# A change to a kernel

A Trainium2 kernel in raw Bass. Each change is traced through the code before it is run; then its result is given, and at the end why.

## The inputs

From the reference program:

~~~python
kernel_name = 'mk_gnn_preln_d4_gnn_r16_3c1c4b'
~~~

The reference program's inputs, by name, type and shape:

~~~text
x: float32 [3125, 128]
src: int32 [100000]
dst: int32 [100000]
edge_type_16: int32 [100000]
edge_weight: float32 [100000]
L0_gnn_W1: float32 [128, 128]
L0_gnn_a_src1: float32 [4, 32]
L0_gnn_a_dst1: float32 [4, 32]
L0_gnn_b1: float32 [128]
L0_gnn_W2: float32 [128, 128]
L0_gnn_a_src2: float32 [4, 32]
L0_gnn_a_dst2: float32 [4, 32]
L0_gnn_b2: float32 [128]
L1_gnn_weights: float32 [4, 128, 128]
L2_gnn_Wself1: float32 [128, 128]
L2_gnn_Wneigh1: float32 [128, 128]
L2_gnn_b1: float32 [128]
L2_gnn_Wself2: float32 [128, 128]
L2_gnn_Wneigh2: float32 [128, 128]
L2_gnn_b2: float32 [128]
L2_gnn_Wself3: float32 [128, 128]
L2_gnn_Wneigh3: float32 [128, 128]
L2_gnn_b3: float32 [128]
L2_gnn_Wskip1: float32 [128, 128]
L2_gnn_Wskip2: float32 [128, 128]
L2_gnn_g1: float32 [128]
L2_gnn_beta1: float32 [128]
L2_gnn_g2: float32 [128]
L2_gnn_beta2: float32 [128]
L2_gnn_g3: float32 [128]
L2_gnn_beta3: float32 [128]
L2_gnn_a1: float32 []
L2_gnn_a2: float32 []
L2_gnn_a3: float32 []
L3_gnn_edge_emb_W: float32 [16, 32]
L3_gnn_msg_W: float32 [128, 160]
L3_gnn_msg_b: float32 [128]
L3_gnn_upd_W: float32 [128, 128]
L3_gnn_upd_b: float32 [128]
L3_gnn_ln_g: float32 [128]
L3_gnn_ln_b: float32 [128]
~~~

## The kernel

This version passes the check below. Parts that the changes do not touch are left out, as marked.

~~~python
from contextlib import ExitStack
import concourse.bass as bass
from concourse import mybir
F32 = mybir.dt.float32
BF16 = mybir.dt.bfloat16
I32 = mybir.dt.int32
ALU = mybir.AluOpType
ACT = mybir.ActivationFunctionType
AX = mybir.AxisListType
N = 3125
D = 128
E = 100000
HEADS = 4
HC = D // HEADS
TYPES = 16
TYPE_ROWS = 96
TYPE_BITS = 8
TYPE_STEP = 256
TP = 128
NT = 25
CH = 7
CW = 448
NP = CH * CW
AQ = 4
AW = NP // AQ
AH = AW // 2
# ... lines 27 to 35 left out
ROUNDS = 120
GA, GB2, GH = 4, 8, 4
# ... lines 38 to 40 left out
PAIR = GA + GB2
RING = 3
# ... lines 43 to 86 left out
def turns(eng, first, last, per, body, order=None, ordered=0, after=None):
# ... lines 88 to 102 left out
def halves(eng, body):
    for t in (0, slice(1, NT - 1), NT - 1):
# ... lines 105 to 111 left out
def group(i, g):
    return slice(g * i, g * i + g) if isinstance(i, int) else bass.ds(i * g, g)
class EdgeSteps:
    def __init__(self, g, areas, dt, upto, ones, loaded, rows, eq_done, summed, targets, copied, added, border_added, carried):
        self.g, self.upto, self.ones = g, upto, ones
        self.loaded, self.rows, self.eq_done, self.summed = loaded, rows, eq_done, summed
# ... lines 118 to 134 left out
def graph_layers(nc, x, src, dst, etype, eweight, W1, as1, ad1, b1, W2, as2, ad2, b2, LW,
                 Wself1, Wneigh1, sb1, Wself2, Wneigh2, sb2, Wself3, Wneigh3, sb3, Wskip1, Wskip2,
                 g1, beta1, g2, beta2, g3, beta3, a1, a2, a3, embW, msgW, msgb, updW, updb, lng, lnb,
                 out):
    with ExitStack() as ctx:
# ... lines 140 to 142 left out
        def S(name):
            if name not in sems:
                sems[name] = ctx.enter_context(nc.semaphore(name))
            return sems[name]
# ... lines 147 to 153 left out
        table_d = nc.dram_tensor("message_table", [NP, D], F32).ap()
        turned_d = nc.dram_tensor("types_and_sources", [TURNED, TP], BF16).ap()
        part_d = nc.dram_tensor("paired_edges", [TP * RW2, 2], I32).ap()
        rows_d = nc.dram_tensor("logit_rows", [2 * HEADS, NT * TP], F32).ap()
        parts_d = nc.dram_tensor("logit_row_parts", [3, 2 * NT * TP], BF16).ap()
        rec_d = nc.dram_tensor("sorted_edges", [TP * NCH, 2], I32).ap()
        fm = sb("feature_major", [128, 9 * NP])
        def arr(k):
            return fm[:, k * NP:(k + 1) * NP]
        X, Dinv, H, Sf, Df, P0, P1, P2, P3 = (arr(k) for k in range(9))
# ... lines 164 to 169 left out
        NM = sb("node_major", [TP, NT, D])
        edges = sb("edges", [TP, 3, EC], I32)
# ... lines 172 to 182 left out
        def col(name):
            if name not in col_at:
                col_at[name] = len(col_at)
                assert len(col_at) <= 64
            return cols[:, col_at[name]:col_at[name] + 1]
        s8 = sb("s8", [TP, NT * HEADS])
        s2 = sb("s2", [TP, NT * HEADS])
        s1 = sb("s1", [TP, NT * HEADS])
        d1 = sb("d1", [TP, HEADS * NT])
        logit = [sb(f"logit_columns{k}", [TP, HEADS * NT]) for k in range(2)]
        loops = sb("loop_counts", [TS, 2, NT])
        selectors = sb("attention_columns", [128, 2 * HEADS])
# ... lines 195 to 200 stand in the diff
        hp = [tiles[:, 3 * NP + s * 256:3 * NP + (s + 1) * 256].rearrange("p (g n) -> p g n", g=2) for s in range(3)]
        den = sb("attention_sum", [128, AW])
        def accs(q):
            a = P2[:, 2 * AW:4 * AW] if q < 2 else fm[:, 3 * NP:3 * NP + 2 * AW]
            return a.rearrange("p (g n) -> p g n", g=2)
        rows = fm[0:TP, 3 * NP:7 * NP].rearrange("p (s k h n) -> p s k h n", s=2, k=2, h=HEADS)
        parts = [rows[:, s, 1, 0, :].bitcast(BF16).rearrange("p (h n) -> p h n", h=2) for s in range(2)]
# ... lines 208 to 233 left out
        idx = sb("target", [TP, 2, GB], I32)
        same = sb("same_key", [TP, 2, GB])
        wrec = sb("copies_then_records", [TP, 2 * NCH])
        rec = wrec[:, :].bitcast(I32).rearrange("p (c k) -> p c k", k=2)
# ... lines 238 to 241 left out
        place_slot = sb("place_slot", [TP, 2, GB], I32)
        rec_slot = sb("record_slot", [TP, 2, GB, 2], I32)
        totals, prefix, chunks, starts = (sb(f"bucket_{n}", [TP, NT]) for n in ("totals", "prefix", "chunks", "starts"))
        chunks_i = sb("bucket_chunks_i", [TP, NT], I32)
        tile_at = sb("tile_of_chunk", [1, NCH], I32)
        lane_row = sb("lane_row", [TP, TP])
# ... lines 248 to 267 left out
        pair_chunks_i = s2[0:COPIES, 0:NT].bitcast(I32)
# ... lines 269 to 271 left out
        part = P1[:, 0:2 * NB].bitcast(I32).rearrange("p (c k) -> p c k", k=2)
        lane = edge_words[:, 0:PAIR * ROUNDS].bitcast(F32).rearrange("p (i j) -> p i j", j=PAIR)
        offset_at = P0[0:1, 0:(ROUNDS + 1) * OFFSETS].bitcast(I32)
# ... lines 275 to 277 left out
        ring_words = PAIR * TP + GB2 * TP + PAIR * TP // 2
        def ring(s, first, n):
            return tiles[0:TP, s * ring_words + first:s * ring_words + first + n]
        hot = [ring(s, 0, PAIR * TP).rearrange("p (b n) -> p b n", n=TP) for s in range(RING)]
        src_hot = [ring(s, PAIR * TP, GB2 * TP).rearrange("p (b n) -> p b n", n=TP) for s in range(RING)]
        type_hot = [ring(s, (PAIR + GB2) * TP, PAIR * TP // 2)[0:TYPE_ROWS].bitcast(BF16).rearrange("p (b n) -> p b n", n=TP)
                    for s in range(RING)]
        msg = [Sf[:, s * GA * TP:(s + 1) * GA * TP].rearrange("p (b n) -> p b n", n=TP) for s in range(GATHERED)]
        pair_rows = [P2[:, s * GB2 * TP:(s + 1) * GB2 * TP].bitcast(BF16).rearrange("p (k n) -> p k n", k=2) for s in range(RING)]
        type_rows = [P3[0:TYPE_ROWS, s * GA * TP // 2:(s + 1) * GA * TP // 2].bitcast(BF16) for s in range(RING)]
        bent = [P3[:, (RING * GA // 2 + s * GH) * TP:(RING * GA // 2 + (s + 1) * GH) * TP].rearrange("p (b n) -> p b n", n=TP)
                for s in range(2)]
        type_sums = [H[:, s * GA * TP:(s + 1) * GA * TP] for s in range(RING)]
        type_rest, type_id = den[0:TYPE_ROWS, 512:640], den[0:TYPE_ROWS, 704:705]
        type_stack = den[0:TYPE_ROWS, 640:704].bitcast(BF16)
# ... lines 293 to 304 left out
        PS = ctx.enter_context(nc.psum_tensor("PS", [128, CH + 1, 512], F32))
        BIG, SM = PS[:, 0:CH, :], PS[:, CH, :]
        big = BIG[:, :, 0:CW]
# ... lines 308 to 317 left out
        kinks = [PS[:, 4 + 2 * h:6 + 2 * h, 0:AH] for h in range(2)]
# ... lines 319 to 324 left out
        def chunk(a, b):
            return a[:, b * CW:(b + 1) * CW]
# ... lines 327 to 340 left out
        asel, adel = mat("asel"), mat("adel")
        weT = sb("weT", [32, D])
        type_part = sb("type_part", [TYPE_ROWS, D])
# ... lines 344 to 356 left out
        def _(sp):
# ... lines 358 to 366 left out
            sp.dma_start(rec_d.rearrange("(p c) k -> p (c k)", p=TP), Dinv[:, 0:2 * NCH].bitcast(I32)).then_inc(S("records_cleared"), 16)
            sp.dma_start(part_d.rearrange("(p c) k -> p (c k)", p=TP), Dinv[:, 0:2 * RW2].bitcast(I32)).then_inc(S("records_cleared"), 16)
# ... lines 369 to 478 left out
            def load_types(i):
                sp.dma_start(type_rows[i % RING], turned_d[i * GA:(i + 1) * GA, :].rearrange("c p -> (c p)").unsqueeze(0)
                             .to_broadcast([TYPE_ROWS, GA * TP])).then_inc(S(f"types_in{i % RING}"), 16)
                sp.dma_start(pair_rows[i % RING], turned_d[NA:NA + 2 * NB, :].rearrange("(k c) p -> k c p", k=2)[:, i * GB2:(i + 1) * GB2, :].rearrange("k c p -> k (c p)").unsqueeze(0)
                             .to_broadcast([TP, 2, GB2 * TP])).then_inc(S(f"types_in{i % RING}"), 16)
# ... lines 484 to 492 left out
            for i in range(RING, ROUNDS):
                sp.wait_ge(S("hots_made"), i - RING + 1)
# ... lines 495 to 503 left out
        def _(pool):
# ... lines 505 to 574 left out
            nc.gpsimd.dma_start(wrec[:, :].bitcast(I32), rec_d.rearrange("(p c) k -> p (c k)", p=TP)).then_inc(S("records_loaded"), 16)
# ... lines 576 to 593 left out
            for i in range(ROUNDS):
                if i >= GATHERED:
                    pool.wait_ge(S("scattered"), i - GATHERED + 2)
                    pool.nop(nofuse=True)
                for a in range(GA):
                    nc.gpsimd.indirect_dma_start(
                        out=msg[i % GATHERED][:, a, :], out_offset=None, in_=table_d,
                        in_offset=bass.IndirectOffsetOnAxis(ap=rec[:, i * GA + a, 0:1], axis=0)).then_inc(S(f"gathered{i % GATHERED}"), 16)
        @block.tensor
        def _(pe):
            pe.nop().then_inc(S("tile_free"), 3)
            pe.nop().then_inc(S("hp_free"), 3)
            def mm(out_ap, lhsT, rhs, start=True, stop=True):
                return nc.tensor.matmul(out_ap, lhsT, rhs, start=start, stop=stop)
# ... lines 608 to 636 left out
            def key_rows(i, s, e, before=None):
# ... lines 638 to 643 left out
                last.then_inc(S(e.rows), 1)
# ... lines 645 to 684 left out
            def chunk_rows():
                pe.wait_ge(S("spare_inputs_made"), 2)
                mm(SM[0:COPIES, 400:401], row_upto, row_total).then_inc(S("spare_results_made"), 1)
                before_group("spare_results_read", 2, 1, 4)
            RANK_TILES = [t for t in range(12, NT) if t % 4 < 2]
            def rank_round(t, b):
# ... lines 691 to 696 left out
                mm(SM[:, 0:MC], picked[:, i, 0:1].to_broadcast([COPIES, TP]), base_parts, False, True).then_inc(S("spare_results_made"), 1)
# ... lines 698 to 730 left out
            def degree(t, u):
# ... lines 732 to 734 left out
                for b in half_banks[u]:
                    w = min(512, NP - b * 512)
                    last = mm(BIG[:, b, 0:w], ones_m[0:n, :], copy_out[u][0:n, b * 512 - HALF[u].start:b * 512 - HALF[u].start + w],
# ... lines 738 to 753 left out
            for layer in range(2):
                W = mat("W1") if layer == 0 else mat("W2")
                if layer == 0:
                    layer_norm(0)
                    pe.wait_ge(S("bucket_totals"), 1)
                    mm(SM[:, 448:448 + NT], upto[:, :], totals[:, :])
                    mm(SM[:, 480:480 + NT], ones_m, totals[:, :]).then_inc(S("bucket_sums"), 1)
# ... lines 761 to 767 left out
                for t in range(NT):
                    n = rows_of(t)
                    last = mm(SM[0:n, 2 * HEADS * t:2 * HEADS * (t + 1)], H[:, t * TP:t * TP + n], selectors[:, :])
# ... lines 771 to 792 left out
                for t in range(NT):
# ... lines 794 to 796 left out
                    for h in range(HEADS):
                        last = nc.tensor.transpose(BIG[0:n, t % CH, h * TP:(h + 1) * TP],
# ... lines 799 to 804 left out
                def add_row(m, t, h):
                    n = rows_of(t)
                    pe.wait_ge(S("kink_made"), t * 2 + (2 * NT * m + h + 1))
                    for u in range(2):
                        last = nc.tensor.matmul(kinks[h][0:n, u, :], ones_b[:, 0:n], parts[m % 2][:, h, u * AH:(u + 1) * AH],
                                                start=False, stop=True, skip_group_check=True)
                    last.then_inc(S("row_added"), 1)
                def attend(m, t, c, k, g):
# ... lines 813 to 819 left out
                    for u in range(2):
                        for e in range(2):
                            last = mm(acc[g][u][64 * e:64 * e + 64], hp[c % 3][0:n, g, 64 * e:64 * e + 64],
                                      U[c % 3][0:n, 2 * g + e, u * AH:(u + 1) * AH], first, stop)
                    if g:
                        last.then_inc(S("hp_free"), 1)
                    elif stop:
                        last.then_inc(S("pair_summed"), 1)
# ... lines 828 to 834 stand in the diff
                for h in range(2):
                    add_row(first_m, 0, h)
                for q in range(AQ):
                    m = first_m + q
                    def body(t, c, k):
                        last = isinstance(t, int) and t == NT - 1
# ... lines 841 to 850 left out
            def turn_parameters():
                for k in range(3):
                    mm(SM[:, 400 + k:401 + k], mean_m, col(f"sb{k + 1}"))
# ... lines 854 to 858 left out
            pe.wait_ge(S("w_copied"), 1)
            for k in range(3):
                aggregate(k)
            for b in range(CH):
                pe.wait_ge(S("krylov_last"), b + 1)
                for k in range(3):
                    mm(big[:, b, :], mat(f"LW{k}"), chunk(V[k], b), k == 0, False)
            pe.wait_ge(S("last_scaled"), 1)
            for b in range(CH):
                mm(big[:, b, :], mat("LW3"), chunk(P1, b), False, True).then_inc(S("lanczos_out"), 1)
            def type_products():
                pe.wait_ge(S("group_copied"), NG * 3)
                mm(SM[0:TYPE_ROWS, 0:D], embT, weT[:, :], True, False)
                mm(SM[0:TYPE_ROWS, 0:D], ones_m[0:1, 0:TYPE_ROWS], msgb_row[:, :], False, True).then_inc(S("types_made"), 1)
            layer_norm(2, type_products)
            pe.wait_ge(S("types_copied"), 1)
            for j in range(3):
                aggregate(3 + j)
                def variance(b):
                    pe.wait_ge(S("sage_square"), CH * j + b + 1)
                    mm(big[:, b, :], mean_m, chunk(P3, b)).then_inc(S("sage_var"), 1)
                for b in range(CH):
                    pe.wait_ge(S("sage_agg"), CH * j + b + 1)
                    mm(big[:, b, :], mat(f"Wself{j + 1}"), chunk(SIN[j], b), True, False)
                    mm(big[:, b, :], mat(f"Wneigh{j + 1}"), chunk(P0, b), False, True).then_inc(S("sage_out"), 1)
# ... lines 884 to 887 left out
                if j < 2:
                    for b in range(CH):
                        pe.wait_ge(S("sage_log"), CH * j + b + 1)
                        last = mm(big[:, b, :], mat(f"Wskip{j + 1}"), chunk(H, b), True, j == 0)
                        if j:
                            last = mm(big[:, b, :], ident, chunk(Sf, b), False, True)
                        last.then_inc(S("skip"), 1)
            layer_norm(6)
            pe.wait_ge(S("h3_ready"), 1)
            for t in range(NT):
                n = rows_of(t)
                last = mm(bigT[0:n, t, :], H[:, t * TP:t * TP + n], asel)
                if t % 4 == 3 or t == NT - 1:
                    last.then_inc(S("msg_x"), 1)
# ... lines 902 to 908 stand in the diff
            def scatter(messages, u, first, at):
                for c, to in enumerate(at):
                    last = nc.tensor.matmul(flat[:, bass.ds(to, TP)], messages[:, c, :], hot[u][:, first + c, :],
                                            start=False, stop=False, skip_group_check=True)
                return last
            def offsets(i, third):
# ... lines 915 to 919 left out
            def fill(u, half, at):
                for c in range(GH):
                    out_ap = SM[:, c * TP:(c + 1) * TP]
                    type_term(out_ap, u, GA + half * GH + c, False)
                    last = nc.tensor.matmul(out_ap, src_hot[u][:, half * GH + c, :], NMf[:, bass.ds(at[c], D)],
                                            start=False, stop=True, skip_group_check=True)
                last.then_inc(S("blocks_filled"), 1)
            def message_round(i, u, g, first):
                before, g_before = (u + RING - 1) % RING, (g + GATHERED - 1) % GATHERED
                at = offsets(i, 0)
                pe.wait_ge(S("hots_made"), i + 1)
                if not first:
                    pe.wait_ge(S("blocks_bent"), i * 3)
                for c in range(GA):
                    last = type_term(SM[:, c * TP:(c + 1) * TP], u, c, True)
                last.then_inc(S("blocks_filled"), 1)
                if not first:
                    scatter(bent[1], before, GA + GH, at[0:4])
# ... lines 938 to 945 left out
                scatter(bent[0], u, GA, offsets(i, 2)).then_inc(S("scattered"), 1)
            for u in range(GATHERED):
                message_round(u, u % RING, u, u == 0)
            with pe.Fori(1, ROUNDS // GATHERED) as i:
                for u in range(GATHERED):
                    message_round(i * GATHERED + u, u % RING, u, False)
            at, more = offsets(ROUNDS, 0), offsets(ROUNDS, 1)
            pe.wait_ge(S("blocks_bent"), 3 * ROUNDS)
            scatter(bent[1], RING - 1, GA + GH, at[0:4])
            pe.wait_ge(S("messages_made"), ROUNDS)
            scatter(msg[GATHERED - 1], RING - 1, 0, more[0:4]).then_inc(S("scattered"), 1)
            product([(adel, P0)], [("update_centred", 1)], "upd_out", ("agg_scaled", 0))
            product([(mean_m, LN[7][3])], [], "ln_var", ("ln_square", CH * LN_AT[7]))
            for g in range(NG):
                pe.wait_ge(S("x_final"), (min(4 * TP * (g + 1), NP) - 1) // CW + 1)
                for t in tiles_of(g):
                    n = rows_of(t)
                    last = nc.tensor.transpose(bigT[0:n, t, :], X[:, t * TP:t * TP + n], ident)
                last.then_inc(S("out_turned"), 1)
        @block.scalar
        def _(act):
# ... lines 967 to 978 left out
            def layer_norm(k, between=None):
                at = CH * LN_AT[k]
                for b in range(CH):
                    act.wait_ge(S("ln_cen"), at + b + 1)
                    A_(chunk(LN[k][3], b), chunk(LN[k][1], b), ACT.Square).then_inc(S("ln_square"), 1)
                if between:
                    between()
                for b in range(CH):
                    act.wait_ge(S("ln_var"), at + b + 1)
                    o.add(A_(chunk(LN[k][2], b), big[:, b, :], ACT.Ln, bias=col("eps5")))
                o.done()
                for b in range(CH):
                    A_(chunk(LN[k][2], b), chunk(LN[k][2], b), ACT.Exp, scale=-0.5).then_inc(S("ln_scale"), 1)
# ... lines 992 to 994 left out
            def copy_group(k, g):
# ... lines 996 to 999 left out
                A_(NM[0:n, tiles_of(g).start:tiles_of(g).stop, :],
                   SM[0:n, 0:TP * len(tiles_of(g))].rearrange("p (t n) -> p t n", n=D), ACT.Copy).then_inc(S("group_copied"), 1)
# ... lines 1002 to 1022 left out
            act.dma_start(msge[:, :], msgW[:, D:D + 32]).then_inc(S("params"), 16)
            act.dma_start(msgb_row[:, :], msgb.rearrange("(o p) -> o p", o=1)).then_inc(S("params"), 16)
            act.dma_start(emb[:, :], embW).then_inc(S("params"), 16)
            for layer in range(2):
                for b in range(CH):
                    act.wait_ge(S("gat_h"), CH * layer + b + 1)
                    A_(chunk(H, b), big[:, b, :], ACT.Copy).then_inc(S("gat_h_copied"), 1)
# ... lines 1030 to 1088 left out
                def exp_e(m, t, c, h):
                    n = rows_of(t)
                    act.wait_ge(S("row_added"), t * 2 + (2 * NT * m + h + 1))
                    A_(two(U[c % 3][0:n, h, :]), kinks[h][0:n], ACT.Exp, bias=by_source(s2, t, h)).then_inc(S("exp_e"), 1)
# ... lines 1093 to 1096 left out
                def copy_sums(q):
# ... lines 1098 to 1101 left out
                    A_(two(accs(q)[:, 1, :]), PS[:, 2:4, 0:AH], ACT.Copy).then_inc(S("sums_copied1"), 1)
# ... lines 1103 to 1130 left out
                for q in range(CH):
                    A_(chunk(P3, q), chunk(P3, q), ACT.Exp, scale=-1.0).then_inc(S("att_inverse"), 1)
# ... lines 1133 to 1136 left out
            def copy_parameters():
# ... lines 1138 to 1146 left out
                act.nop().then_inc(S("w_copied"), 1)
            layer_norm(1, copy_parameters)
            for k in range(4):
# ... lines 1150 to 1152 left out
                A_(col("t1"), col("t0"), ACT.Sqrt).then_inc(S("norm2_root"), 1)
# ... lines 1154 to 1156 left out
            def copy_types():
                act.wait_ge(S("types_made"), 1)
                A_(type_part[:, :], SM[0:TYPE_ROWS, 0:D], ACT.Copy).then_inc(S("types_copied"), 1)
            layer_norm(2, copy_types)
            for j in range(3):
                for g in range(NG):
                    copy_group(3 + j, g)
                def centre(b):
                    act.wait_ge(S("sage_out"), CH * j + b + 1)
                    A_(chunk(P2, b), big[:, b, :], ACT.Identity, bias=col(f"csb{j + 1}")).then_inc(S("sage_cen"), 1)
                def square(b):
                    act.wait_ge(S("sage_cen"), CH * j + b + 1)
                    A_(chunk(P3, b), chunk(P2, b), ACT.Square).then_inc(S("sage_square"), 1)
                def log(b):
                    act.wait_ge(S("sage_var"), CH * j + b + 1)
                    A_(chunk(P3, b), big[:, b, :], ACT.Ln, bias=col("eps5")).then_inc(S("sage_log"), 1)
                def scale(b):
                    A_(chunk(P3, b), chunk(P3, b), ACT.Exp, scale=-0.5).then_inc(S("sage_scale"), 1)
                def negative(b):
                    act.wait_ge(S("sage_z"), CH * j + b + 1)
                    A_(chunk(P3, b), chunk(P2, b), ACT.Relu, bias=col(f"nbeta{j + 1}"), scale=-1.0).then_inc(S("sage_neg"), 1)
# ... lines 1178 to 1198 left out
            def copy_type_sums(i):
                act.wait_ge(S("blocks_filled"), 3 * i + 1)
                A_(type_sums[i % RING], SM[:, 0:GA * TP], ACT.Copy).then_inc(S("blocks_bent"), 1)
# ... lines 1202 to 1220 left out
        def _(dve):
# ... lines 1222 to 1224 left out
            def signal(name):
                dve.nop().then_inc(S(name), 1)
# ... lines 1227 to 1232 left out
            def layer_norm(k, relu_to=None, between=None):
                src_arr, cen, dev, _ = LN[k]
                at = CH * LN_AT[k]
                for b in range(CH):
                    dve.wait_ge(S("ln_mean"), at + b + 1)
                    v.tensor_tensor(chunk(cen, b), chunk(src_arr, b), big[:, b, :], ALU.subtract).then_inc(S("ln_cen"), 1)
# ... lines 1239 to 1256 left out
            def add_to_x(a):
                for b in range(CH):
                    v.tensor_tensor(chunk(X, b), chunk(X, b), chunk(a, b), ALU.add).then_inc(S("ln_in"), 1)
# ... lines 1260 to 1264 left out
            def edge_steps(e):
                def equal(i, s, reused):
                    dve.wait_ge(S(e.rows), i + 1)
                    if reused:
                        dve.wait_ge(S(e.summed), i - 1)
                    v.tensor_scalar(e.border_eq[s], turned_keys[s], border_key[:, 1 - s:2 - s], None,
                                    ALU.is_equal, ALU.add, accum_out=border_ahead[:, s:s + 1]).then_inc(S(e.eq_done), 1)
                    v.tensor_copy(border_key[:, s:s + 1], ks[:, s, e.g - 1:e.g]).then_inc(S(e.eq_done), 1)
                    for b in range(e.g):
                        v.tensor_scalar(e.columns(s, b, b, e.g).rearrange("p (a n) -> p a n", n=TP),
                                        turned_keys[s][:, b:e.g, :], ks[:, s, b:b + 1], None,
                                        ALU.is_equal, ALU.add, accum_out=same[:, s, b:b + 1]).then_inc(S(e.eq_done), 1)
# ... lines 1277 to 1313 left out
            def count_buckets():
                o(v.tensor_scalar(mark_i, dstI, 7, None, ALU.logical_shift_right))
                o(v.tensor_scalar(bucket, mark_i, 1.0, None, ALU.add))
                for b in range(NT):
                    o(v.tensor_scalar(mark, bucket, float(b + 1), None, ALU.is_equal, ALU.add, accum_out=totals[:, b:b + 1]))
                signal("bucket_totals")
                one = ones_m[:, 0:1].to_broadcast([TP, TP])
                o(v.tensor_tensor_scan(lane_row[:, :], one, one, 0.0, ALU.mult, ALU.add))
                dve.wait_ge(S("bucket_sums"), 1)
                o(v.tensor_tensor(prefix[:, :], SM[:, 448:448 + NT], totals[:, :], ALU.subtract))
# ... lines 1324 to 1327 left out
                o(v.tensor_tensor(starts[:, :], starts[:, :], chunks[:, :], ALU.subtract))
# ... lines 1329 to 1338 left out
                signal("tiles_made")
            def rank_bucket(turn):
                which = bass.ds(turn, 1)
                o(v.tensor_scalar(mark, bucket, lane_row[:, which], None, ALU.is_equal))
# ... lines 1343 to 1345 left out
            def place_edges():
                o(v.tensor_copy(dstI, place))
                o(v.tensor_scalar(mark_i, dstI, 7, None, ALU.logical_shift_right))
                o(v.tensor_scalar(dstI, dstI, TP - 1, None, ALU.bitwise_and))
                o(v.scalar_tensor_tensor(dstI, dstI, float(NCH), mark_i, ALU.mult, ALU.add))
                signal("places_made")
# ... lines 1352 to 1357 left out
            o(v.tensor_copy(junk_f[:, :], junk_i[:, :]))
            junk_steps(GB, junkD, keyF)
            for k in range(3):
                o(v.tensor_copy(w3[:, :, k], wF))
                if k < 2:
                    o(v.tensor_tensor(wF, wF, w3[:, :, k], ALU.subtract))
# ... lines 1364 to 1366 left out
            signal("keys_made")
            dve.wait_ge(S("first_params"), 16 * n_first)
            for layer in range(2):
                for k, name in enumerate(("as", "ad")):
                    o(v.tensor_scalar(selectors[:, k * HEADS:(k + 1) * HEADS], block_m[:, 0:D:HC], col(f"{name}{layer + 1}"), None, ALU.mult))
                signal("terms_made")
                dve.wait_ge(S("columns_summed"), layer + 1)
                sums = SM[:, 0:2 * HEADS * NT].rearrange("p (t k) -> p t k", k=2 * HEADS)
                for n, t in ((TP, slice(0, NT - 1)), (TL, slice(NT - 1, NT))):
# ... lines 1376 to 1379 left out
                signal("terms_made")
# ... lines 1381 to 1391 left out
                def body(t, u):
                    dve.wait_ge(S("mask_made"), t * 2 + (2 * NT * layer + u + 1))
                    n = rows_of(t)
                    for h in range(HEADS):
                        part = seg[0:n, h, HALF[u]]
                        if isinstance(t, int) and t == 0:
                            v.tensor_scalar(part, mask[u], s1[:, h:h + 1], None, ALU.subtract).then_inc(S("seg_step"), 1)
# ... lines 1399 to 1402 left out
                        v.scalar_tensor_tensor(part, mask[u][0:n, :], sc, part, ALU.subtract, ALU.min).then_inc(S("seg_step"), 1)
                halves(dve, body)
                if layer == 0:
                    dve.wait_ge(S("deg_used"), 2 * NT)
                    o(v.tensor_scalar(Dinv, flat[:, 0:NP], 1.0, None, ALU.max))
                    signal("deg_read")
# ... lines 1409 to 1414 stand in the diff
                    v.tensor_reduce(smax[0:n, t, :], BIG[0:n, t % CH, 0:HEADS * TP].rearrange("p (h n) -> p h n", h=HEADS),
                                    AX.X, ALU.min).then_inc(S("smax_made"), 1)
                dve.wait_ge(S("smax_made"), NT * (layer + 1))
                low = logit[1][:, :]
                o(v.scalar_tensor_tensor(by_head(low), smax[:, :, :].rearrange("p t h -> p h t"), -1.0, s_by_head, ALU.mult, ALU.max))
                o(v.tensor_tensor(low, low, d1[:, :], ALU.add))
# ... lines 1421 to 1428 stand in the diff
                for k in range(3):
                    o(v.tensor_copy(row_parts[:, k, :], whole))
                    if k < 2:
# ... lines 1432 to 1437 stand in the diff
                    v.tensor_scalar(p3, p3, 1e-16, None, ALU.max).then_inc(S("sums_bounded"), 1)
                def copy_sums(q):
                    m = AQ * layer + q
                    dve.wait_ge(S("pair_summed"), m + 1)
                    if m:
                        dve.wait_ge(S("placed"), 16 * 2 * HEADS * m)
                    v.tensor_copy(two(accs(q)[:, 0, :]), PS[:, 0:2, 0:AH]).then_inc(S("sums_copied0"), 1)
                def logits(q, t, c):
                    base, n = NT * (AQ * layer + q), rows_of(t)
                    dve.wait_ge(S("hp_free"), t + (base + 1))
                    for h in range(2, HEADS):
                        i = t * HEADS + h
                        sc = s8[0:n, i:i + 1] if isinstance(t, int) else s8[:, bass.ds(i, 1)]
                        v.scalar_tensor_tensor(U[c % 3][0:n, h, :], rows[0:n, q % 2, 0, h, :], sc, rows[0:n, q % 2, 1, h, :],
# ... lines 1452 to 1479 left out
                for q in range(CH):
                    dve.wait_ge(S("att_inverse"), CH * layer + q + 1)
                    v.tensor_tensor(chunk(P1, q), chunk(P2, q), chunk(P3, q), ALU.mult).then_inc(S("att_scaled"), 1)
# ... lines 1483 to 1487 left out
            square_sum(H, H, "t0")
            o(v.tensor_scalar(col("t0"), col("t0"), 1e-12, None, ALU.max))
            signal("norm2")
            dve.wait_ge(S("norm2_root"), 1)
            o(v.reciprocal(col("t2"), col("t1")))
            for j in range(1, 4):
                for name in ("Wself", "Wneigh"):
                    o(v.tensor_reduce(col("t0"), mat(f"{name}{j}"), AX.X, ALU.add))
                    o(v.tensor_scalar(col("t0"), col("t0"), -1.0 / D, None, ALU.mult))
                    o(v.tensor_scalar(mat(f"{name}{j}"), mat(f"{name}{j}"), col("t0"), None, ALU.add))
# ... lines 1498 to 1500 left out
            def column_tiles():
# ... lines 1502 to 1508 left out
                o(v.tensor_scalar(col("lane_id").bitcast(I32), junk_i[:, 0:1], TP - 1, None, ALU.bitwise_and))
                o(v.tensor_copy(col("lane_id"), col("lane_id").bitcast(I32)))
                o(v.tensor_scalar(col("junk_id"), col("lane_id"), float((NB - NA) * TP), None, ALU.add))
# ... lines 1512 to 1516 left out
            def mark_sources():
# ... lines 1518 to 1522 left out
                for i in range(NT):
                    o.add(v.tensor_scalar(marks[i], code, float(i + 1), None, ALU.is_equal))
                o.done()
                signal("spare_inputs_made")
# ... lines 1527 to 1533 left out
            def pair_bases():
# ... lines 1535 to 1561 left out
                for r in (slice(32, 64), slice(64, 96)):
                    o(v.tensor_copy(base_parts[r, :], rest[r, :]))
                o(v.tensor_tensor(rest[64:96, :], rest[64:96, :], base_parts[64:96, :], ALU.subtract))
                o(v.tensor_copy(base_parts[64:96, :], rest[64:96, :]))
                signal("spare_inputs_made")
            def place_pairs():
                for i in range(NT):
                    dve.wait_ge(S("spare_results_made"), i + 3)
                    v.scalar_tensor_tensor(ranked, code, float(i + 1), SM[:, 0:MC], ALU.is_equal, ALU.mult).then_inc(S("spare_results_read"), 1)
# ... lines 1571 to 1574 left out
                o(v.tensor_scalar(place2_i, place2_i, TP - 1, None, ALU.bitwise_and))
                o(v.scalar_tensor_tensor(place2_i, place2_i, float(RW2), spare_i, ALU.mult, ALU.add))
                signal("places_made")
# ... lines 1578 to 1582 left out
            for j in range(3):
                for b in range(CH):
                    bank_summed(dve, j, b)
                    o.add(v.tensor_tensor_reduce(chunk(P2, b), big[:, b, :], chunk(V[j], b), 1.0, 0.0, ALU.mult, ALU.add, alphas[:, b:b + 1]))
                o.done()
                o(v.tensor_reduce(col("alpha"), alphas[:, :], AX.X, ALU.add))
                o(v.tensor_scalar(col("alpha"), col("alpha"), -1.0, col("t2"), ALU.mult, ALU.mult))
                def along(b):
                    if j:
                        ins = v.scalar_tensor_tensor(chunk(P2, b), chunk(V[j], b), col("alpha"), chunk(P3, b), ALU.mult, ALU.add)
                    else:
                        ins = v.tensor_scalar(chunk(P2, b), chunk(V[j], b), col("alpha"), None, ALU.mult)
# ... lines 1595 to 1597 left out
                for b in range(CH):
# ... lines 1599 to 1601 left out
                    v.scalar_tensor_tensor(chunk(P1, b), big[:, b, :], col("t2"), chunk(P2, b), ALU.mult, ALU.add).then_inc(S(done), 1)
                dve.wait_ge(S(done), at + CH)
                square_sum(P1, P1, "t0")
                signal("norm2")
# ... lines 1606 to 1615 left out
                else:
                    o(v.tensor_scalar(mat("LW3"), mat("LW3"), col("t2"), None, ALU.mult))
                    signal("last_scaled")
            for b in range(CH):
                dve.wait_ge(S("lanczos_out"), b + 1)
                v.scalar_tensor_tensor(chunk(X, b), big[:, b, :], 0.0, chunk(X, b), ALU.max, ALU.add).then_inc(S("ln_in"), 1)
            layer_norm(2, H)
            dve.wait_ge(S("degree_inverse"), 1)
            def split_records():
                dve.wait_ge(S("records_loaded"), 32)
                def stage(r):
# ... lines 1627 to 1631 left out
                    for at, n, records, ops in ((0, NA, rec[:, 0:NA, 1], (TYPE_BITS, TYPES - 1, ALU.logical_shift_right, ALU.bitwise_and)),
                                                (NA, NB, part[:, :, 1], (TYPE_BITS, TYPES - 1, ALU.logical_shift_right, ALU.bitwise_and)),
                                                (NA + NB, NB, part[:, :, 0], (TP - 1, None, ALU.bitwise_and))):
                        a, b = max(first, at), min(stop, at + n)
                        if a < b:
                            o(v.tensor_scalar(to[:, a - first:b - first].bitcast(I32), records[:, a - at:b - at], *ops))
                    o(v.tensor_copy(to, to.bitcast(I32)))
                    signal("spare_inputs_made")
                def read_turned(r):
# ... lines 1641 to 1643 left out
                    signal("spare_results_read")
                stage(0)
                stage(1)
                for ahead, records, n in ((0, rec[:, 0:NA, 1], GA), (GA, part[:, :, 1], GB2)):
                    to = lane[:, :, ahead:ahead + n]
                    o(v.tensor_scalar(to.bitcast(I32), records.rearrange("p (i j) -> p i j", j=n), TYPE_STEP - 1, None, ALU.bitwise_and))
                    o(v.tensor_copy(to, to.bitcast(I32)))
                for r in range(STAGES):
# ... lines 1652 to 1663 stand in the diff
                                           ALU.mult, ALU.mult).then_inc(S("sage_z"), 1)
                def bent(b):
                    dve.wait_ge(S("sage_neg"), CH * j + b + 1)
                    v.scalar_tensor_tensor(chunk(P0 if j else Sf, b), chunk(P3, b), col(f"slope{j + 1}"), chunk(P2, b),
                                           ALU.mult, ALU.add).then_inc(S("sage_bent"), 1)
                def result(b):
# ... lines 1670 to 1672 left out
                    if j == 0:
                        v.scalar_tensor_tensor(chunk(Df, b), chunk(Sf, b), col("beta1"), big[:, b, :],
                                               ALU.add, ALU.add).then_inc(S("part_ready"), 1)
                    elif j == 1:
                        v.scalar_tensor_tensor(chunk(Sf, b), chunk(P0, b), col("beta12"), big[:, b, :],
                                               ALU.add, ALU.add).then_inc(S("part_ready"), 1)
                    else:
                        v.scalar_tensor_tensor(chunk(X, b), chunk(P0, b), col("beta3"), chunk(X, b),
# ... lines 1681 to 1684 left out
                        scaled(b + 1)
                    bent(b)
                    if b:
                        result(b - 1)
                result(CH - 1)
            layer_norm(6, H)
# ... lines 1691 to 1711 stand in the diff
            sources, targets = (part[0:1, :, k].rearrange("p (i j) -> p i j", j=GB2) for k in range(2))
            for half, first in ((0, 4), (1, 12)):
                o(v.tensor_scalar(at[:, 0:ROUNDS, first:first + GH], sources[:, :, half * GH:(half + 1) * GH], TP * 31, None, ALU.bitwise_and))
            for half, first, later in ((0, 16, 0), (1, 0, 1)):
                o(v.tensor_scalar(at[:, later:ROUNDS + later, first:first + GH], targets[:, :, half * GH:(half + 1) * GH], 5, TP * 31,
# ... lines 1717 to 1749 stand in the diff
            for b in range(CH):
                at = slice(b * 512, min(b * 512 + 512, N))
                v.tensor_tensor(P0[:, at], flat[:, at], Dinv[:, at], ALU.mult).then_inc(S("agg_scaled"), 1)
            for b in range(CH):
                dve.wait_ge(S("upd_out"), b + 1)
                v.tensor_tensor(chunk(P2, b), big[:, b, :], chunk(Df, b), ALU.add).then_inc(S("ln_cen"), 1)
            def stretched(b):
                dve.wait_ge(S("ln_scale"), CH * LN_AT[7] + b + 1)
                v.scalar_tensor_tensor(chunk(P2, b), chunk(P2, b), col("lng"), chunk(P3, b),
                                       ALU.mult, ALU.mult).then_inc(S("out_scaled"), 1)
            stretched(0)
            for b in range(CH):
# ... lines 1762 to 1764 left out
                v.tensor_tensor(chunk(X, b), chunk(X, b), chunk(P2, b), ALU.add).then_inc(S("x_final"), 1)
# ... lines 1766 to 1772 left out
def kernel(**inputs):
# ... lines 1774 to 1785 left out
    args.append(nc.dram_tensor("out_0_dram", (N, D), _mybir.dt.float32, kind="ExternalOutput").ap())
# ... lines 1787 to 1789 left out
~~~

## The check

Each version is built for the chip and then run in the instruction-level simulator with its race detector on. The run must end, and the outputs must be finite and agree with the reference within bounds. A version can fail by a data race, a semaphore race, a deadlock, NaN or inf, wrong values, a read of memory that it has not written, or a refusal by the build. The simulator fills memory that was never written with NaN and refuses most reads of bytes that still belong to an earlier tile. The race detector takes semaphore waits and drains, with what follows from them, as order. Queue order serves between TensorE's matmuls and transposes, except in the row-tile case below; on another engine it does not order a compute instruction's write after an earlier compute instruction's read, whatever the distance. It also counts as data races, when nothing orders them, two engines on one PSUM bank and 32-partition quadrant, reads included; two matmuls from different row tiles of one tiling mode into one bank and quadrant; and two Pool instructions in which different Q7 cores both read or both write the same 16 partitions, the cores being counted from each operand's start partition. A wait on an engine's compute instruction covers its earlier compute instructions. Most reads of SBUF or PSUM bytes last written under another tensor's name are refused, padding included.

## Change 1, to the kernel above

~~~diff
--- before.py
+++ after.py
@@ -195,6 +195,7 @@
         smax = sb("smax", [TP, NT, HEADS])
         ident, mean_m, ones_m, block_m = mat("ident"), mat("mean"), mat("ones"), mat("block")
         zeros = sb("zeros", [TP, 512])[:, :]
+        zeros_b = zeros.bitcast(BF16)
         junk_i = sb("junk_i", [TP, GB], I32)
         junk_f = sb("junk_f", [TP, GB])
         U = [tiles[:, s * NP:(s + 1) * NP].rearrange("p (h n) -> p h n", h=HEADS) for s in range(3)]
@@ -828,7 +829,7 @@
                 pe.wait_ge(S("rows_turned"), layer + 1)
                 for h in range(2):
                     for u in range(2):
-                        last = mm(kinks[h][:, u, :], zeros[:, 0:TP], zeros[:, 0:AH])
+                        last = mm(kinks[h][:, u, :], zeros_b[:, 0:TP], zeros_b[:, 0:AH])
                 last.then_inc(S("primed"), 1)
                 pe.wait_ge(S("rows_in0"), 16 * 3 * (2 * layer + 1))
                 first_m = AQ * layer
@@ -902,7 +903,7 @@
             product([(mean_m, Df)], [("msg_x_copied", CH), ("update_source", 1)], "source_mean")
             for b in range(CH):
                 pe.wait_ge(S("source_centred"), b + 1)
-                nc.tensor.matmul(BIG[:, b, :], zeros[:, 0:D], zeros, start=True, stop=False, skip_group_check=True)
+                nc.tensor.matmul(BIG[:, b, :], zeros_b[:, 0:D], zeros_b[:, 0:512], start=True, stop=False, skip_group_check=True)
             pe.wait_ge(S("tiles_made"), 2)
             def type_term(out_ap, u, c, stop):
                 return nc.tensor.matmul(out_ap, type_hot[u][:, c, :], type_stack[:, :], start=True, stop=stop, skip_group_check=True)
@@ -1409,6 +1410,7 @@
                     dve.wait_ge(S("loops_moved"), 16)
                     o(v.tensor_scalar(loops[:, 1, :], loops[:, 0, :], 1.0, None, ALU.add))
                     signal("loops_made")
+                o(v.memset(rows[:, 0, 1, 0, :], 0.0))
                 for t in range(NT):
                     dve.wait_ge(S("seg_turned"), NT * layer + t + 1)
                     n = rows_of(t)
@@ -1421,8 +1423,6 @@
                 o(v.scalar_tensor_tensor(low, low, 0.2, low, ALU.mult, ALU.max))
                 o(v.tensor_tensor(logit[0][:, 2 * NT:], d1[:, 2 * NT:], low[:, 2 * NT:], ALU.subtract))
                 o(v.scalar_tensor_tensor(low, d1[:, :], 0.2, low, ALU.mult, ALU.subtract))
-                for s in range(2):
-                    o(v.memset(rows[:, s, 1, 0, :], 0.0))
                 signal("columns_made")
                 dve.wait_ge(S("rows_turned"), layer + 1)
                 whole = turned_rows[0:2 * NT, 1, :]
@@ -1432,6 +1432,7 @@
                         o(v.tensor_tensor(row_rest, whole, row_parts[:, k, :], ALU.subtract))
                         whole = row_rest
                 signal("row_split")
+                o(v.memset(rows[:, 1, 1, 0, :], 0.0))
                 def bound(q):
                     p3 = wide(P3, q)
                     dve.wait_ge(S("placed"), 16 * 2 * HEADS * (AQ * layer + q + 1))
@@ -1652,12 +1653,42 @@
                     read_turned(r)
                     if r + 2 < STAGES:
                         stage(r + 2)
+            def lane_hots(i):
+                u = i % RING
+                if i >= RING:
+                    dve.wait_ge(S("scattered"), i - RING + 2)
+                for b in range(PAIR):
+                    v.tensor_scalar(hot[u][:, b, :], lane_row[:, :], lane[:, i, b:b + 1], None, ALU.is_equal)
+            def row_hots(i):
+                u = i % RING
+                dve.wait_ge(S(f"types_in{u}"), 32 * (i // RING + 1))
+                v.tensor_scalar(type_hot[u][:, 0:GA, :].rearrange("p b n -> p (b n)"), type_rows[u], type_id, None, ALU.is_equal)
+                v.tensor_scalar(type_hot[u][:, GA:PAIR, :].rearrange("p b n -> p (b n)"), pair_rows[u][0:TYPE_ROWS, 0, :], type_id, None, ALU.is_equal)
+                v.tensor_scalar(src_hot[u].rearrange("p b n -> p (b n)"), pair_rows[u][:, 1, :], col("lane_id"), None,
+                                ALU.is_equal).then_inc(S("hots_made"), 1)
             for j in range(3):
                 if j == 2:
                     split_records()
                 for b in range(CH):
                     bank_summed(dve, 3 + j, b)
                     v.tensor_tensor(chunk(P0, b), big[:, b, :], chunk(Dinv, b), ALU.mult).then_inc(S("sage_agg"), 1)
+                if j == 2:
+                    dve.wait_ge(S("w_copied"), 1)
+                    o(v.tensor_reduce(col("t0"), adel, AX.X, ALU.add))
+                    o(v.tensor_scalar(col("t0"), col("t0"), -1.0 / D, None, ALU.mult))
+                    o(v.tensor_scalar(adel, adel, col("t0"), None, ALU.add))
+                    signal("update_centred")
+                    o(v.tensor_scalar(type_id[:, :].bitcast(I32), junk_i[0:TYPE_ROWS, 0:1], 31, None, ALU.bitwise_and))
+                    o(v.tensor_copy(type_id[:, :], type_id[:, :].bitcast(I32)))
+                    dve.wait_ge(S("types_copied"), 1)
+                    o(v.tensor_copy(type_stack[:, :], type_part[:, :]))
+                    o(v.tensor_tensor(type_rest[:, :], type_part[:, :], type_stack[:, :], ALU.subtract))
+                    for r in (slice(32, 64), slice(64, 96)):
+                        o(v.tensor_copy(type_stack[r, :], type_rest[r, :]))
+                    o(v.tensor_tensor(type_rest[64:96, :], type_rest[64:96, :], type_stack[64:96, :], ALU.subtract))
+                    o(v.tensor_copy(type_stack[64:96, :], type_rest[64:96, :]))
+                    lane_hots(0)
+                    lane_hots(1)
                 def scaled(b):
                     dve.wait_ge(S("sage_scale"), CH * j + b + 1)
                     v.scalar_tensor_tensor(chunk(P2, b), chunk(P2, b), col(f"g{j + 1}"), chunk(P3, b),
@@ -1691,21 +1722,6 @@
             signal("h3_ready")
             o(v.tensor_scalar(Df, H, col("updb"), None, ALU.add))
             signal("update_source")
-            dve.wait_ge(S("w_copied"), 1)
-            o(v.tensor_reduce(col("t0"), adel, AX.X, ALU.add))
-            o(v.tensor_scalar(col("t0"), col("t0"), -1.0 / D, None, ALU.mult))
-            o(v.tensor_scalar(adel, adel, col("t0"), None, ALU.add))
-            signal("update_centred")
-            o(v.tensor_scalar(X, X, col("lnb"), None, ALU.add))
-            o(v.tensor_scalar(type_id[:, :].bitcast(I32), junk_i[0:TYPE_ROWS, 0:1], 31, None, ALU.bitwise_and))
-            o(v.tensor_copy(type_id[:, :], type_id[:, :].bitcast(I32)))
-            dve.wait_ge(S("types_copied"), 1)
-            o(v.tensor_copy(type_stack[:, :], type_part[:, :]))
-            o(v.tensor_tensor(type_rest[:, :], type_part[:, :], type_stack[:, :], ALU.subtract))
-            for r in (slice(32, 64), slice(64, 96)):
-                o(v.tensor_copy(type_stack[r, :], type_rest[r, :]))
-            o(v.tensor_tensor(type_rest[64:96, :], type_rest[64:96, :], type_stack[64:96, :], ALU.subtract))
-            o(v.tensor_copy(type_stack[64:96, :], type_rest[64:96, :]))
             at = offset_at.rearrange("p (i j) -> p i j", j=OFFSETS)
             o(v.memset(offset_at[:, 0:OFFSETS].bitcast(F32), 0.0))
             o(v.memset(offset_at[:, ROUNDS * OFFSETS:].bitcast(F32), 0.0))
@@ -1717,33 +1733,24 @@
                                   ALU.logical_shift_right, ALU.bitwise_and))
             o(v.tensor_copy(at[:, 1:ROUNDS + 1, 8:8 + GA], tile_at[:, 0:NA].rearrange("p (i j) -> p i j", j=GA)))
             signal("tiles_made")
-            for b in range(CH):
-                dve.wait_ge(S("source_mean"), b + 1)
-                v.tensor_tensor(chunk(Df, b), chunk(Df, b), big[:, b, :], ALU.subtract).then_inc(S("source_centred"), 1)
-            dve.wait_ge(S("source_centred"), CH)
-            def make_hots(i):
-                u = i % RING
-                if i >= RING:
-                    dve.wait_ge(S("scattered"), i - RING + 2)
-                for b in range(PAIR):
-                    v.tensor_scalar(hot[u][:, b, :], lane_row[:, :], lane[:, i, b:b + 1], None, ALU.is_equal)
-                dve.wait_ge(S(f"types_in{u}"), 32 * (i // RING + 1))
-                v.tensor_scalar(type_hot[u][:, 0:GA, :].rearrange("p b n -> p (b n)"), type_rows[u], type_id, None, ALU.is_equal)
-                v.tensor_scalar(type_hot[u][:, GA:PAIR, :].rearrange("p b n -> p (b n)"), pair_rows[u][0:TYPE_ROWS, 0, :], type_id, None, ALU.is_equal)
-                v.tensor_scalar(src_hot[u].rearrange("p b n -> p (b n)"), pair_rows[u][:, 1, :], col("lane_id"), None,
-                                ALU.is_equal).then_inc(S("hots_made"), 1)
             def add_types(i):
                 u = i % RING
                 dve.wait_ge(S("blocks_bent"), 3 * i + 1)
                 dve.wait_ge(S(f"gathered{i % GATHERED}"), 16 * GA * (i // GATHERED + 1))
                 rows_ = msg[i % GATHERED].rearrange("p b n -> p (b n)")
                 v.tensor_tensor(rows_, rows_, type_sums[u], ALU.add).then_inc(S("types_added"), 1)
-            make_hots(0)
-            make_hots(1)
+            row_hots(0)
+            row_hots(1)
+            for b in range(CH):
+                dve.wait_ge(S("source_mean"), b + 1)
+                v.tensor_tensor(chunk(Df, b), chunk(Df, b), big[:, b, :], ALU.subtract).then_inc(S("source_centred"), 1)
+            dve.wait_ge(S("source_centred"), CH)
             for i in range(ROUNDS):
                 add_types(i)
                 if i + 2 < ROUNDS:
-                    make_hots(i + 2)
+                    lane_hots(i + 2)
+                    row_hots(i + 2)
+            o(v.tensor_scalar(X, X, col("lnb"), None, ALU.add))
             dve.wait_ge(S("table_out"), 16 * CH)
             o(v.memset(P0[:, N:NP], 0.0))
             dve.wait_ge(S("scattered"), ROUNDS + 1)
~~~

### Trace

1. The hunks in order:
   - `zeros_b` is a BF16 view of `zeros`, [TP, 1024].
   - The `kinks` primer (PSUM banks 4 to 7) takes `zeros_b`.
   - The `BIG` clear before the message rounds takes `zeros_b`.
   - In the attention layers, `memset(rows[:, 0, 1, 0, :])` moves ahead of the `smax` loop.
   - The two-slot memset before `columns_made` goes.
   - `memset(rows[:, 1, 1, 0, :])` is placed after `signal("row_split")`.
   - `make_hots` is split into `lane_hots` and `row_hots`. `lane_hots(0)`, `lane_hots(1)`, the centring of `adel` and the building of `type_stack` move to sage step j == 2.
   - The same block leaves the place after `h3_ready`.
   - `row_hots(0)`, `row_hots(1)` move ahead of the `source_centred` loop, and `X + lnb` moves behind the round loop.

2. Is the BF16 zero operand legal? AW = 3136 / 4 = 784 and AH = 392. The primer reads `zeros_b[:, 0:TP]` and 392 columns, and the clear reads 128 and 512, all inside 1024. Both operands of each matmul are BF16 and the output is fp32 in one bank. The view keeps the tensor name `zeros`, so the bytes are zero under that name. K stays 128. The primer still uses start=True and `add_row` accumulates with BF16 operands as before. Nothing is wrong here.

3. The addresses of the two memsets: `rows` is `fm[0:TP, 3 * NP:7 * NP]` split as s=2, k=2, h=4, n=784. `rows[:, 0, 1, 0, :]` is words 4*NP to 4*NP+784, the head of Df. `rows[:, 1, 1, 0, :]` is words 6*NP to 6*NP+784, the head of P1. `parts[s]` is the BF16 view of exactly these bytes, [TP, 2, 784].

4. Does the early Df memset meet a live user? The loop after it waits `seg_turned`, so PE may still be transposing the segment data. Its home, `seg`, is defined in left-out lines. Slot 0 going early while slot 1 stays late is consistent with P1, and not Df, belonging to that data. DVE has passed every `mask_made` wait through `halves(dve, body)`, and in layer 0 `deg_used` as well. No printed line puts a live reader in Df at this point. Later the DMA into `parts[0]` must follow the memset, and both `columns_made` and `row_split` come after it on DVE. Slot 0 closes as far as the print goes.

5. Slot 1: which signal covers the memset? The old order was both memsets, then `signal("columns_made")`, `wait_ge(rows_turned)`, the three-way split and `signal("row_split")`. Any DMA behind either signal was therefore ordered after both memsets. The new order is `signal("row_split")`, then `o(v.memset(rows[:, 1, 1, 0, :], 0.0))`. Neither signal covers the write now.

6. Who else writes those bytes? `add_row` multiplies `ones_b[:, 0:n]` with `parts[m % 2][:, h, ...]`, all partitions summed. The zeros fill the partitions that the split rows do not occupy; the rows themselves are `logit_row_parts`, a DRAM tensor [3, 2 * NT * TP], filled from `row_parts` after `row_split` and loaded into `parts[s]`. PE shows three loads per slot turn: `wait_ge(rows_in0, 16 * 3 * (2 * layer + 1))`. So the load for m = 0 goes to slot 0 and that for m = 1 to slot 1, both released through `row_split`.

7. Layer 0 by hand. DVE signals `row_split` = 1 and issues the P1 memset. The sync queue sees `row_split` = 1, stores the parts to DRAM, waits for them, and loads m = 0 into slot 0. With two slots, m = 1 has no earlier user of slot 1 in layer 0, so its load needs no reuse wait; reuse begins at m = 2. The m = 1 load writes three partitions of words 6*NP on. Nothing printed orders it after the memset: the only DVE signals behind the memset come from the attention steps, such as `sums_copied0`. A DMA round trip of about 2 µs each way would let the memset win in time, but the check takes only semaphore waits and drains as order.

8. Could a left-out wait save it? The sync queue's lines 369 to 478 are left out. A load of m = 1 held behind an attention step's signal would order the pair, and that cannot be excluded. A double buffer loaded ahead is the more natural reading of `rows_in0` and two slots. Layer 1 raises the same question for m = 5.

9. `lane_hots(0)` and `lane_hots(1)` write `tiles`: `ring_words` = 1536 + 1024 + 768 = 3328, so words 0 to 1535 and 3328 to 4863. Does `aggregate(5)` still read tiles there? DVE has passed `bank_summed(dve, 5, b)` for all seven banks, and the Trainium skill says matmuls complete in program order, so the last aggregate's reads are over. `lane` is finished by `split_records` through `o` earlier in j == 2. This closes.

10. `type_stack` and `type_id` lie in `den`, columns 512 to 704. The inputs `types_copied` and `w_copied` are raised by ACT around `layer_norm(1)` and `layer_norm(2)`, long before. `col("t0")` is used only in ordered DVE steps there. No printed sage line uses `den`.

11. Can `row_hots(0)` deadlock ahead of `source_centred`? It waits `types_in0` >= 32. The source rows are `turned_d` and the destinations are P2 and P3, both last used by the layer norm before. `source_mean` waits `msg_x_copied` and `update_source`, already raised or independent of DVE's later work. The sync wait before the first loads is left out; no printed line makes it depend on `source_centred`. Later loads wait `hots_made` >= i - 2, which now rises earlier. At i = 3 the wait is 1, met by `row_hots(0)`. In the rounds, `lane_hots(3)` waits `scattered` >= 2 and then `row_hots(3)` follows, exactly the old sequence; the last, i = 119, waits 118.

12. `hots_made` is raised by the last instruction of `row_hots`, after `lane_hots` on DVE, so PE's wait covers `hot[u]`. `X + lnb` at the end runs before `stretched` and the final addition to X, and no printed round reads X. The values stay equal.

13. Ranking: the slot 1 memset of step 7 is the one write stripped of its signal, met in layer 0 before any message round. By the printed order the memset and the slot 1 load of `parts` are unordered. The rest closes, apart from the unseen homes of `seg` and the first sync wait for types. The forecast is a data race, with real doubt because the load's waits are left out.

Verdict before the run: it fails with a data race (chance of passing: 42 in 100).

### Result

The version failed with a data race.

~~~text
RaceCondition: Single-core race (core 0)
WRITE(feature_major) without proper synchronization with prior op WRITE(feature_major) which is DVE instruction #2158, but this WRITE is only synchronized with DVE instructions through #2157. The current op is SDMA packets on HWDGE queue of SP (qSPDynamicHW) engines 0,1,2 (#168 on engine 0).
Prior Instruction I-20230 : DVE Memset out=[dt.float32@feature_major_set+18816:[[28224, 128], [1, 784]]] mode=Const constant=0  update:S[dve_order]++1
Current Instruction I-198 :  SP DMACopy out=[dt.bfloat16@feature_major_set+37632:[[56448, 3], [784, 2], [1, 784]]] in=[dt.bfloat16@logit_row_parts_set+784:[[3200, 6], [1, 1], [1, 784]]] queue=qSPDynamicHW mode=Copy oob_is_err=True cce_op=AluOpType.bypass single_packet=False ant_dge_precooked=False  update:S[rows_in1]+=16
~~~

## Trying a fix

Step 7 found it: DVE #2158 writes `feature_major` words 18816 to 19599, slot 1 of `parts`, and the SP load raising `rows_in1` follows only #2157. The memset needs `row_split` behind it and `columns_made` before it, where the passing kernel already overwrites these bytes.

~~~diff
--- before.py
+++ after.py
@@ -1425,4 +1425,5 @@
                 o(v.scalar_tensor_tensor(low, d1[:, :], 0.2, low, ALU.mult, ALU.subtract))
                 signal("columns_made")
+                o(v.memset(rows[:, 1, 1, 0, :], 0.0))
                 dve.wait_ge(S("rows_turned"), layer + 1)
                 whole = turned_rows[0:2 * NT, 1, :]
@@ -1433,5 +1434,4 @@
                         whole = row_rest
                 signal("row_split")
-                o(v.memset(rows[:, 1, 1, 0, :], 0.0))
                 def bound(q):
                     p3 = wide(P3, q)
~~~

The `row_split` signal now follows the slot 1 memset in both layers, so the load is ordered after it. The `smax` waits still come first, and no count changes. The bytes stayed zero past `columns_made` in the passing kernel, so nothing else should write them there. The larger risk is later and was hidden by this race: `row_hots(0)` ahead of `source_centred`, the early `lane_hots` writes to `tiles`, and `den`, all next to left-out lines. Chance of passing: 68 in 100.

The patched version passed the check.

The run confirms that the slot 1 memset ahead of `row_split` closes the race, and that the other hunks draw no fault in this check; the patched version was not run on a chip. The patch cures the fault. It gives up only the memset's place behind `row_split`. "`columns_made` before it" is no need: the passing kernel clears before that signal. That no left-out line writes these bytes was inferred.

## Why change 1 failed

The rule, that two writes to the same bytes, other than two by TensorE's matmuls and transposes, need an order that follows from semaphore waits or drains, comes from the check and the message; the Trainium skill also calls unsynchronized access to the same memory a real hazard. Before the change both memsets preceded `columns_made`, and so `row_split` too.

On a chip, a late memset would wipe the loaded logit rows. The memset starts at once while the load likely follows a DRAM store at about 2 µs fixed cost, so harm is unclear.

The trace in hindsight. The forecast was right, and steps 5 to 7 decided it. The result settles the doubt of step 8: no left-out wait orders the load after the memset.

Step 4 guessed at the home of `seg`, step 10 at other users of `den`, and step 11 at the last users of P2 and P3 and the first types load. The patched version passes with those parts unchanged, so the check found no fault there.

To carry over. When a write moves past a semaphore signal on its engine, look for every access to the same bytes, by a DMA or another engine, that relied on that signal to come after the write; each now needs other order after it, such as a wait on a later signal, unless it already has one.
